# A change to a kernel

A Trainium2 kernel in raw Bass. Each change is traced through the code before it is run; then its result is given, and at the end why.

## The inputs

From the reference program:

~~~python
kernel_name = 'mk_macaron_d1_jaxref_r4_acb5e0'
_drawn_inputs = setup_inputs
def setup_inputs(seed: int=0):
    np.random.seed(seed)
    _w = jnp.asarray
    def _L0_attn_setup():
        import jax, jax.numpy as jnp
        import numpy as np
        B, S, D, H = (2, 512, 256, 16)
        DK = D // H
        NEG = -65504.0
        key = jax.random.key(seed)
        ks = jax.random.split(key, 5)
        scale = 1.0 / np.sqrt(D)
        return {'x': jax.random.normal(ks[0], (B, S, D), dtype=jnp.float32), 'W_q': jax.random.normal(ks[1], (D, D), dtype=jnp.float32) * scale, 'W_k': jax.random.normal(ks[2], (D, D), dtype=jnp.float32) * scale, 'W_v': jax.random.normal(ks[3], (D, D), dtype=jnp.float32) * scale, 'W_o': jax.random.normal(ks[4], (D, D), dtype=jnp.float32) * scale}
    _L0_attn_in = _L0_attn_setup()
    def _L0_ffn_setup():
        import jax, jax.numpy as jnp
        import numpy as np
        B, S, D = (4, 1024, 256)
        H = 1024
        RH = 256
        E = 16
        K = 2
        NS = 1
        def _swiglu(x, w1, w2, w3):
            return jax.nn.silu(x @ w1) * (x @ w2) @ w3
        key = jax.random.key(seed)
        ks = jax.random.split(key, 9)
        s = 0.02
        return {'x': jax.random.normal(ks[0], (B, S, D), dtype=jnp.float32), 'router_w': jax.random.normal(ks[1], (D, E), dtype=jnp.float32) * s, 'expert_bias': jnp.zeros((E,), dtype=jnp.float32), 'shared_w1': jax.random.normal(ks[2], (NS, D, H), dtype=jnp.float32) * s, 'shared_w2': jax.random.normal(ks[3], (NS, D, H), dtype=jnp.float32) * s, 'shared_w3': jax.random.normal(ks[4], (NS, H, D), dtype=jnp.float32) * s, 'routed_w1': jax.random.normal(ks[5], (E, D, RH), dtype=jnp.float32) * s, 'routed_w2': jax.random.normal(ks[6], (E, D, RH), dtype=jnp.float32) * s, 'routed_w3': jax.random.normal(ks[7], (E, RH, D), dtype=jnp.float32) * s}
    _L0_ffn_in = _L0_ffn_setup()
    _d = {'L0_attn_x': _L0_attn_in['x'], 'L0_attn_W_q': _L0_attn_in['W_q'], 'L0_attn_W_k': _L0_attn_in['W_k'], 'L0_attn_W_v': _L0_attn_in['W_v'], 'L0_attn_W_o': _L0_attn_in['W_o'], 'L0_ffn_router_w': _L0_ffn_in['router_w'], 'L0_ffn_expert_bias': _L0_ffn_in['expert_bias'], 'L0_ffn_shared_w1': _L0_ffn_in['shared_w1'], 'L0_ffn_shared_w2': _L0_ffn_in['shared_w2'], 'L0_ffn_shared_w3': _L0_ffn_in['shared_w3'], 'L0_ffn_routed_w1': _L0_ffn_in['routed_w1'], 'L0_ffn_routed_w2': _L0_ffn_in['routed_w2'], 'L0_ffn_routed_w3': _L0_ffn_in['routed_w3']}
    _x0 = _d['L0_attn_x']
    _d['L0_attn_x'] = jax.random.normal(jax.random.fold_in(jax.random.key(seed), 1), (8, 512, 256), dtype=_x0.dtype)
    del _x0
    return _d
def setup_inputs(seed=0):
    import zlib
    import numpy as np
    out = dict(_drawn_inputs(seed))
    spreads = {'L0_ffn_expert_bias': (0.0, 0.54)}
    factors = {'L0_ffn_router_w': 5.86,
     'L0_ffn_routed_w1': 4.339,
     'L0_ffn_routed_w2': 4.295,
     'L0_ffn_routed_w3': 4.292}
    for name, (base, spread) in spreads.items():
        noise = np.random.default_rng([zlib.crc32(name.encode()), seed]).standard_normal(out[name].shape)
        drawn = base * np.exp(spread * noise) if base else spread * noise
        out[name] = jnp.asarray(drawn.astype(out[name].dtype))
    for name, factor in factors.items():
        out[name] = (out[name] * factor).astype(out[name].dtype)
    return out
~~~

## The kernel

This version passes the check below. Parts that the changes do not touch are left out, as marked.

~~~python
import math
from contextlib import ExitStack
import concourse.bass as bass
from concourse import mybir
P = 128
F32 = mybir.dt.float32
F32R = mybir.dt.float32r
BF16 = mybir.dt.bfloat16
I32 = mybir.dt.int32
U32 = mybir.dt.uint32
ALU = mybir.AluOpType
ACT = mybir.ActivationFunctionType
AX = mybir.AxisListType
CT = 4
CHUNK = CT * P
EPS = 1e-5
TOPK = 2
class Shapes:
    def __init__(self, x, router_w, shared_w1, routed_w1):
        self.B, self.S, self.D = x.shape
# ... lines 21 to 29 left out
        most = (self.T * TOPK + self.E * (P - 1)) // P
        self.NB = -(-most // 4) * 4
        assert self.S == CHUNK and self.D % P == 0 and self.RH == self.D
class Mem:
# ... lines 34 to 41 left out
    def sems(self, name, n):
        return [self.sem(f"{name}{i}") for i in range(n)]
def setup(nc, z, g, dram):
    with ExitStack() as ctx:
# ... lines 46 to 51 left out
        def _(pool):
# ... lines 53 to 58 left out
            done(nc.gpsimd.affine_select(out=g.ident[:], in_=g.ident[:], compare_op=ALU.not_equal, fill=1.0,
                                         base=0, pattern=[[-1, P]], channel_multiplier=1))
            done(nc.gpsimd.memset(g.before[:], 1.0))
            done(nc.gpsimd.affine_select(out=g.before[:], in_=g.before[:], compare_op=ALU.is_gt, fill=0.0,
                                         base=0, pattern=[[1, P]], channel_multiplier=-1))
            done(nc.gpsimd.memset(g.ones[:], 1.0))
            done(nc.gpsimd.memset(g.zero[:], 0.0))
# ... lines 66 to 68 left out
            done(nc.gpsimd.iota(g.blk_i[:], pattern=[[1, z.NB]], base=0, channel_multiplier=0))
# ... lines 70 to 74 left out
        def _(sp):
# ... lines 76 to 80 left out
            load(g.rw[:], dram.router_w.rearrange("(k p) e -> p k e", p=P))
            load(g.bias[:], dram.expert_bias.rearrange("(o e) -> o e", o=1).to_broadcast([P, E]))
            sp.wait_ge(loaded, n)
def norm_first(nc, z, g, dram, x_src):
    with ExitStack() as ctx:
# ... lines 86 to 95 left out
        x_in = m.sems("x_in", 2)
# ... lines 97 to 105 left out
        xn_out = m.sems("xn_out", 2)
        block = ctx.enter_context(nc.Block())
        @block.sync
        def _(sp):
# ... lines 110 to 113 left out
            def store(c, c2, u, more):
                sp.wait_ge(normed, c + 1)
                sp.sem_inc(g.held, 1)
                sp.dma_start(dram.xn[bass.ds(c * CHUNK, CHUNK), :].rearrange("(t p) d -> p t d", p=P), xn[:, u]
                             ).then_inc(xn_out[u], 16)
                if more:
                    sp.wait_ge(x_in[u], c2 * 16 + 32)
                    sp.sem_inc(g.held, 1)
                    load(c + 4, u)
                sp.wait_ge(xnT_in, c + 1)
                sp.sem_inc(g.held, 1)
                sp.dma_start(dram.xnT[:, :, bass.ds(c * CHUNK, CHUNK)], xnT[:, u]).then_inc(xn_out[u], 16)
# ... lines 126 to 138 left out
        def _(dve):
            def tile(c, t):
                return x[:, bass.ds(c * (CT * z.D) + t * z.D, z.D)]
            def moments(c, c2, u):
# ... lines 143 to 146 left out
                dve.sem_inc(g.held, 1)
# ... lines 148 to 228 left out
def feed_forward(nc, z, g, dram, tag, x_src, fill, out):
    KD, KR, E, NT, RH = z.KD, z.KR, z.E, z.NT, z.RH
    TE = NT * E
    NB, NC = z.NB, z.NC
    BEHIND = NC - 3
    with ExitStack() as ctx:
# ... lines 235 to 239 left out
        def early(shape):
            at, n = used[0], math.prod(shape)
            used[0] += n
            axes = dict(zip("abc", shape))
            names = " ".join(axes)
            return ewf[:, at:at + n].rearrange(f"p ({names}) -> p {names}", **axes)
        raw12 = early([KD, 2, z.SH])
        raw3 = early([z.JS, z.D])
        sw12 = m.sb("sw12", [P, 2, KD, 2, z.SH], F32R)
        sw3 = m.sb("sw3", [P, 2, z.JS, z.D], F32R)
        rawx = m.sb("rawx", [P, KD, CHUNK])
        xparts = m.sb("xparts", [P, 2, 2, KD, CHUNK], F32R)
        xr = m.sb("xr", [P, 2, CT, z.D])
        sil = m.sb("sil", [P, 2, CHUNK])
        hid = m.sb("hid", [P, 2, CHUNK])
        hparts = m.sb("hparts", [P, 2, 2, CHUNK], F32R)
        score, sel, tmp, one1, one2 = (early([NT, E]) for _ in range(5))
        count, upto = early([E, NT]), early([E, NT])
        both = m.sb("both", [P, NT, E], BF16)
        top = m.sb("top", [P, 6, NT])
        small = m.sb("small", [P, 8, E])
        small_i = m.sb("small_i", [P, 2, E], I32)
        bexp = m.sb("bexp", [1, NB])
        bexp_i = m.sb("bexp_i", [1, NB], I32)
        slot_f = m.sb("slot_f", [P, NT, TOPK])
        xq = m.sb("xq", [P, 4, CT // 2, z.D])
        bcmp = early([NB, E])[0:1]
        xs = rawx[:].rearrange("p k (s d) -> p (k s) d", d=z.D)
        silr, hr = sil[:, 0].rearrange("p (s d) -> p s d", s=2), sil[:, 1].rearrange("p (s d) -> p s d", s=2)
        xsT, hrT = hid[:, 0].rearrange("p (s d) -> p s d", s=2), hid[:, 1].rearrange("p (s d) -> p s d", s=2)
        yr = xq[:, 0:2].rearrange("p u t d -> p (u t) d")
        assert used[0] <= E * KD * 2 * RH and KD * CHUNK == 4 * z.D and CHUNK == 2 * RH
        GS = 4
        GW = CT * TOPK * z.D
        yg = ewf[:, 0:GS * GW].rearrange("p (s t k d) -> p s t k d", s=GS, t=CT, k=TOPK)
        acc = ewf[:, GS * GW:GS * GW + 2 * CT * z.D].rearrange("p (u t d) -> p u t d", u=2, t=CT)
        xb0 = GS * GW + 2 * CT * z.D
        xb = ewf[:, xb0:xb0 + (NC - BEHIND) * CT * z.D].rearrange("p (u t d) -> p u t d", u=NC - BEHIND, t=CT)
        bank = [m.ps(f"bank{i}", [P, 512]) for i in range(8)]
        psA, psB = bank[0:2], bank[2:4]
        psO = [bank[4 + t // 2][:, (t % 2) * z.D:(t % 2 + 1) * z.D] for t in range(CT)]
        psR, psC = bank[6], bank[7]
        rUp, rTx, rTh, rY = bank[0:2], bank[2], bank[3], bank[4:6]
        sw_in = m.sems("sw_in", 6)
        w_hi = m.sem("w_hi")
        w_lo01 = m.sem("w_lo01")
        w_lo = m.sem("w_lo")
        ew_in = m.sem("ew_in")
        rawx_ld = m.sem("rawx_ld")
        x_hi = m.sem("x_hi")
        x_lo = m.sem("x_lo")
        xr_ld = m.sems("xr_ld", 2)
        sh_st = m.sems("sh_st", 2)
        scored = m.sem("scored")
        rt = m.sem("rt")
        picked = m.sem("picked")
        ranked = m.sem("ranked")
        placed = m.sem("placed")
        weighed = m.sem("weighed")
        a_done = m.sem("a_done")
        b_done = m.sem("b_done")
        s_done = m.sem("s_done")
        h_done = m.sem("h_done")
        h_hi = m.sem("h_hi")
        h_lo = m.sem("h_lo")
        o_done = m.sem("o_done")
        sh_done = m.sem("sh_done")
        xb_ld = m.sems("xb_ld", NC - BEHIND)
        xq_ld = m.sems("xq_ld", 4)
        scat = m.sems("scat", 4)
        all_scat = m.sem("all_scat")
        xs_ld = m.sems("xs_ld", 4)
        tx_done = m.sem("tx_done")
        xT_ev = m.sem("xT_ev")
        rup_done = m.sem("rup_done")
        rs_done = m.sem("rs_done")
        rh_done = m.sem("rh_done")
        th_done = m.sem("th_done")
        hT_ev = m.sem("hT_ev")
        dn_done = m.sem("dn_done")
# ... lines 320 to 326 stand in the diff
        block = ctx.enter_context(nc.Block())
        LAST = NB + 1
        def steps(eng, body):
            for r in range(4):
                body(0, r, lambda lag, n=r: 0 <= n - lag < NB)
            assert (NB // 4 - 2) % 3 == 0
            with eng.Fori(0, (NB // 4 - 2) // 3) as turn:
                for part in range(3):
                    for r in range(4):
                        body(turn * 3 + (part + 1), r, lambda lag: True)
            for n in range(NB - 4, LAST + 1):
                body(n // 4, n % 4, lambda lag, n=n: 0 <= n - lag < NB)
        def chunks_before(eng, body):
            for c in range(BEHIND):
                body(c, c // 2, c % 2, c == 0, False)
        def chunks_behind(eng, body):
            for c in range(BEHIND, NC):
                body(c, c // 2, c % 2, c == BEHIND, c == NC - 1)
        HALF = z.SH // 2
        cols = [(w, h) for h in range(2) for w in range(2)]
        PIECES = ([(raw12[:, :, w, h * HALF:(h + 1) * HALF], sw12[:, :, :, w, h * HALF:(h + 1) * HALF])
                   for w, h in cols]
                  + [(raw3[:, h * (z.JS // 2):(h + 1) * (z.JS // 2)], sw3[:, :, h * (z.JS // 2):(h + 1) * (z.JS // 2)])
                     for h in range(2)])
        @block.sync
        def _(sp):
            def load_x(c):
                sp.dma_start(rawx[:], dram.xnT[:, :, bass.ds(c * CHUNK, CHUNK)]).then_inc(rawx_ld, 16)
            def load_res(c, u):
                sp.dma_start(xr[:, u], x_src[bass.ds(c * CHUNK, CHUNK), :].rearrange("(t p) d -> p t d", p=P)
                             ).then_inc(xr_ld[u], 16)
            def store(c, u):
                sp.wait_ge(sh_done, c * 4 + 8)
                sp.sem_inc(g.held, 1)
                sp.dma_start(dram.sh[bass.ds(c * CHUNK, CHUNK), :].rearrange("(t p) d -> p t d", p=P), xr[:, u]
                             ).then_inc(sh_st[u], 16)
            load_x(0)
            wsrc = [w.rearrange("(k p) n -> p k n", p=P) for w in (dram.shared_w1, dram.shared_w2, dram.shared_w3)]
            for i, (w, h) in enumerate(cols):
                sp.dma_start(PIECES[i][0], wsrc[w][:, :, h * HALF:(h + 1) * HALF]).then_inc(sw_in[i], 16)
            for h in range(2):
                sp.dma_start(PIECES[4 + h][0], wsrc[2][:, h * (z.JS // 2):(h + 1) * (z.JS // 2), :]
                             ).then_inc(sw_in[4 + h], 16)
            load_res(0, 0)
            load_res(1, 1)
            sp.wait_ge(x_lo, 1)
            load_x(1)
            PER = E // (BEHIND - 1)
            assert PER * (BEHIND - 1) == E
            def load_expert(e):
                for dst, src in ((ew12[:, e, :, 0:RH], dram.routed_w1), (ew12[:, e, :, RH:], dram.routed_w2),
                                 (ew3[:, e], dram.routed_w3)):
                    sp.dma_start(dst, src[e].rearrange("(k p) n -> p k n", p=P)).then_inc(ew_in, 16)
            def fetch(q, r):
                sp.wait_ge(tx_done, q * 4 + r + 1)
                sp.sem_inc(g.held, 1)
                sp.dma_start(xs[:, r], dram.xs[bass.ds(q * (4 * P) + r * P, P), :]).then_inc(xs_ld[r], 16)
            def put(q, r):
                sp.wait_ge(y_done, q * 4 + r + 3)
                sp.sem_inc(g.held, 1)
                sp.dma_start(dram.ys[bass.ds(q * (4 * P) + r * P, P), :], yr[:, r]).then_inc(y_st[r], 16)
            for c in range(2, BEHIND + 1):
                sp.wait_ge(x_lo, c)
                load_x(c)
                if c == 2:
                    sp.wait_ge(weighed, 1)
                    sp.wait_ge(w_lo, 4)
                for e in range((c - 2) * PER, (c - 1) * PER):
                    load_expert(e)
                store(c - 2, c % 2)
                if c < BEHIND:
                    sp.wait_ge(sh_st[c % 2], c // 2 * 16)
                    load_res(c, c % 2)
            sp.wait_ge(x_lo, BEHIND + 1)
            sp.wait_ge(all_scat, 1)
            for r in range(4):
                fetch(0, r)
            store(BEHIND - 1, (BEHIND - 1) % 2)
            with sp.Fori(0, NB // 4 - 1) as q:
                for r in range(4):
                    fetch(q + 1, r)
                    put(q, r)
            for r in range(4):
                put(NB // 4 - 1, r)
            sp.wait_ge(tx_done, NB + 4)
            load_x(BEHIND + 1)
            for i in range(NC - BEHIND):
                sp.dma_start(xb[:, i], x_src[bass.ds((BEHIND + i) * CHUNK, CHUNK), :].rearrange("(t p) d -> p t d", p=P)
                             ).then_inc(xb_ld[i], 16)
            for u in range(2):
                sp.wait_ge(sh_st[u], 16 * ((BEHIND + 1 - u) // 2))
            def load_acc(c, u):
                sp.dma_start(acc[:, u], dram.sh[bass.ds(c * CHUNK, CHUNK), :].rearrange("(t p) d -> p t d", p=P)
                             ).then_inc(acc_ld[u], 16)
            def store_out(c, u, src):
                sp.dma_start(out[bass.ds(c * CHUNK, CHUNK), :].rearrange("(t p) d -> p t d", p=P), src
                             ).then_inc(out_st[u], 16)
            load_acc(0, 0)
            load_acc(1, 1)
            sp.wait_ge(x_lo, BEHIND + 2)
            load_x(BEHIND + 2)
            for c in range(BEHIND):
                sp.wait_ge(summed, c + 1)
                store_out(c, c % 2, acc[:, c % 2])
                if c + 2 < BEHIND:
                    sp.wait_ge(out_st[c % 2], c // 2 * 16 + 16)
                    load_acc(c + 2, c % 2)
            for c in range(BEHIND, NC):
                sp.wait_ge(summed, c + 1)
                sp.wait_ge(sh_done, c * CT + CT + 4)
                store_out(c, c % 2, xb[:, c - BEHIND])
            for r in range(4):
                sp.wait_ge(y_st[r], 16 * (NB // 4 + 1))
            for u in range(2):
                sp.wait_ge(out_st[u], 16 * (NC // 2))
        @block.gpsimd
        def _(pool):
            for i, (raw, parts) in enumerate(PIECES[2:]):
                pool.wait_ge(w_hi, i + 3)
                nc.gpsimd.tensor_tensor(parts[:, 1], raw, parts[:, 0], ALU.subtract).then_inc(w_lo, 1)
            HT = CT // 2
            NH = NT // HT
            def load(h):
                pool.dma_start(xq[:, h % 4], dram.xn[bass.ds(h * HT * P, HT * P), :].rearrange("(t p) d -> p t d", p=P)
                               ).then_inc(xq_ld[h % 4], 16)
            def send(h):
                pool.wait_ge(xq_ld[h % 4], 16 * (h // 4 + 1))
                pool.sem_inc(g.held, 1)
                for t in range(HT):
                    for k in range(TOPK):
                        at = TOPK * (h * HT + t) + k
                        nc.gpsimd.indirect_dma_start(
                            dram.xs, bass.IndirectOffsetOnAxis(ap=g.slot[:, at:at + 1], axis=0),
                            xq[:, h % 4, t, :], None).then_inc(scat[h % 4], 16)
            per = 16 * HT * TOPK
# ... lines 462 to 467 stand in the diff
            pool.sem_inc(g.held, 1)
            for h in range(NH):
                send(h)
                if h >= 1 and h + 3 < NH:
                    pool.wait_ge(scat[(h - 1) % 4], per * ((h - 1) // 4 + 1))
                    load(h + 3)
            for s in range(4):
                pool.wait_ge(scat[s], per * (NH // 4))
            pool.sem_inc(all_scat, 1)
            def gather(c):
                if c >= GS:
# ... lines 479 to 490 stand in the diff
            for c in range(NC):
                gather(c)
        @block.scalar
        def _(act):
            def split_x(c, u):
                act.wait_ge(rawx_ld, c * 16 + 16)
                nc.scalar.copy(xparts[:, u, 0], rawx[:]).then_inc(x_hi, 1)
            nc.scalar.activation(score.rearrange("p t e -> p (t e)"), g.logits[:], ACT.Sigmoid).then_inc(scored, 1)
            split_x(0, 0)
# ... lines 500 to 510 stand in the diff
                    act.wait_ge(a_done, n + 1)
                    nc.scalar.activation(sil[:, j % 2, :], psA[j % 2][:, :], ACT.Silu).then_inc(s_done, 1)
                    act.wait_ge(h_done, n + 3)
                    nc.scalar.copy(hparts[:, j % 2, 0], hid[:, j % 2]).then_inc(h_hi, 1)
                    if j == 2 and not last:
                        split_x(c + 1, 1 - u)
            chunks_before(act, chunk)
            act.sem_inc(xT_ev, 1)
            def step(q, r, has):
                i = q * 4 + r
                if has(0):
                    act.wait_ge(rup_done, i + 3)
                    nc.scalar.activation(silr[:, r % 2, :], rUp[r % 2][:, 0:RH], ACT.Silu).then_inc(rs_done, 1)
                if has(-1):
                    evacuate(i + 1, (r + 1) % 2)
            def evacuate(i, s):
                act.wait_ge(tx_done, i + 5)
                act.wait_ge(rup_done, i + 1)
                nc.scalar.copy(xsT[:, s, :], rTx[:, 0:KD * P]).then_inc(xT_ev, 1)
            evacuate(0, 0)
            steps(act, step)
            chunks_behind(act, chunk)
        @block.vector
        def _(dve):
            dve.sem_inc(h_done, 2)
            dve.sem_inc(sh_done, 4)
            n = [0]
            def link(ins):
                n[0] += 1
                ins.then_inc(rt, 1)
                dve.wait_ge(rt, n[0])
            v = nc.vector
            over_t = lambda a: a.rearrange("p (o e) -> p o e", o=1).to_broadcast([P, NT, E])
            over_e = lambda a: a.rearrange("p (t o) -> p t o", o=1).to_broadcast([P, NT, E])
            def low_x(u, c):
                dve.wait_ge(x_hi, c + 1)
                v.tensor_tensor(xparts[:, u, 1], rawx[:], xparts[:, u, 0], ALU.subtract).then_inc(x_lo, 1)
            def largest(k):
                link(v.tensor_reduce(top[:, k, :], sel, AX.X, ALU.max))
                link(v.tensor_tensor(tmp, sel, over_e(top[:, k, :]), ALU.is_equal))
            def first_of(k, one):
                link(v.tensor_tensor(tmp, tmp, over_t(g.rev[:]), ALU.mult))
                link(v.tensor_reduce(top[:, 2 + k, :], tmp, AX.X, ALU.max))
                link(v.tensor_tensor(one, over_t(g.rev[:]), over_e(top[:, 2 + k, :]), ALU.is_equal))
            def biased():
                dve.wait_ge(scored, 1)
                link(v.tensor_tensor(sel, score, over_t(g.bias[:]), ALU.add))
                largest(0)
            def without_first():
                link(v.scalar_tensor_tensor(sel, one1, -3.0e38, sel, ALU.mult, ALU.add))
                largest(1)
            def second():
                first_of(1, one2)
                link(v.tensor_tensor(both[:], one1, one2, ALU.add))
                dve.sem_inc(picked, 1)
            def gates(k, one):
                link(v.tensor_tensor(tmp, score, one, ALU.mult))
                link(v.tensor_reduce(top[:, 4 + k, :], tmp, AX.X, ALU.add))
                link(v.tensor_scalar(g.gate[:, :, k], top[:, 4 + k, :], 0.5, None, ALU.mult))
            def tile_counts():
                dve.wait_ge(ranked, 1)
                link(v.tensor_copy(count, psC[:, :].rearrange("p (t e) -> p e t", e=E)))
                link(v.tensor_tensor_scan(upto.rearrange("p e t -> p (e t)"), g.keep[:].rearrange("p e t -> p (e t)"),
                                          count.rearrange("p e t -> p (e t)"), 0.0, ALU.mult, ALU.add))
            def expert_blocks():
                link(v.tensor_scalar(small[:, 0, :], upto[:, :, NT - 1], float(P - 1), None, ALU.add))
                link(v.tensor_copy(small_i[:, 0, :], small[:, 0, :]))
                link(v.tensor_single_scalar(small_i[:, 1, :], small_i[:, 0, :], int(math.log2(P)),
                                            ALU.logical_shift_right))
                link(v.tensor_copy(small[:, 1, :], small_i[:, 1, :]))
                link(v.memset(small[:, 2, :], 1.0))
                link(v.tensor_tensor_scan(small[:, 3, :], small[:, 2, :], small[:, 1, :], 0.0, ALU.mult, ALU.add))
                link(v.tensor_tensor(small[:, 4, :], small[:, 3, :], small[:, 1, :], ALU.subtract))
                link(v.tensor_scalar(small[:, 5, :], small[:, 4, :], float(P), None, ALU.mult))
            def ranks():
                link(v.tensor_tensor(upto, upto, count, ALU.subtract))
                link(v.tensor_tensor(upto, upto, small[:, 5, :].rearrange("p (e o) -> p e o", o=1)
                                     .to_broadcast([P, E, NT]), ALU.add))
                link(v.tensor_tensor(sel, psR[:, :].rearrange("p (t e) -> p t e", e=E),
                                     upto.rearrange("p e t -> p t e"), ALU.add))
            def slots():
                for k, one in enumerate((one1, one2)):
                    link(v.tensor_tensor(tmp, sel, one, ALU.mult))
                    link(v.tensor_reduce(slot_f[:, :, k], tmp, AX.X, ALU.add))
                link(v.tensor_copy(g.slot[:], slot_f[:].rearrange("p t k -> p (t k)")))
                dve.sem_inc(placed, 1)
            def block_experts():
                link(v.tensor_tensor(bcmp, small[0:1, 3, :].rearrange("p (o e) -> p o e", o=1).to_broadcast([1, NB, E]),
                                     g.blk[0:1, :].rearrange("p (b o) -> p b o", o=1).to_broadcast([1, NB, E]),
                                     ALU.is_le))
                link(v.tensor_reduce(bexp[:], bcmp, AX.X, ALU.add))
                link(v.tensor_scalar(bexp[:], bexp[:], float(E - 1), None, ALU.min))
                link(v.tensor_copy(bexp_i[:], bexp[:]))
            def residual(c):
                if c < BEHIND:
                    dve.wait_ge(xr_ld[c % 2], c // 2 * 16 + 16)
                    rows = xr[:, c % 2]
                else:
                    dve.wait_ge(xb_ld[c - BEHIND], 16)
                    if c == NC - 1:
                        dve.wait_ge(summed, NC)
                    rows = xb[:, c - BEHIND]
                for t in range(CT):
                    if t % 2 == 0:
                        dve.wait_ge(o_done, c * CT + t + 2)
                    v.scalar_tensor_tensor(rows[:, t, :], psO[t], 0.5, rows[:, t, :],
                                           ALU.mult, ALU.add).then_inc(sh_done, 1)
            def routing(n):
                if n == 0:
                    biased()
                elif n == 1:
                    first_of(0, one1)
                elif n == 2:
                    without_first()
                elif n == 3:
                    second()
                elif n == 5:
                    tile_counts()
                elif n == 6:
                    expert_blocks()
                elif n == 7:
                    ranks()
                elif n == 9:
                    slots()
                elif n == 10:
                    block_experts()
                elif n in (11, 12):
                    gates(n - 11, (one1, one2)[n - 11])
                    if n == 12:
                        dve.sem_inc(weighed, 1)
            def chunk(c, c2, u, fresh, last):
                for j in range(z.JS):
                    n = c * z.JS + j
                    dve.wait_ge(s_done, n + 1)
                    dve.wait_ge(b_done, n + 1)
                    v.tensor_tensor(hid[:, j % 2], sil[:, j % 2, :], psB[j % 2][:, :], ALU.mult).then_inc(h_done, 1)
                    dve.wait_ge(h_hi, n + 1)
                    v.tensor_tensor(hparts[:, j % 2, 1], hid[:, j % 2], hparts[:, j % 2, 0], ALU.subtract
                                    ).then_inc(h_lo, 1)
                    if j == 0 and not fresh:
                        residual(c - 1)
                    if j == 3 and not last:
                        low_x(1 - u, c + 1)
                    if c < 2:
                        routing(n)
                    if (n - BEHIND * z.JS) in COMBINE_AT:
                        combine(*COMBINE_AT[n - BEHIND * z.JS])
            FIRST_HALF = [3, 6, 8, 11, 14, 16, 19, 22]
            COMBINE_AT = {FIRST_HALF[c] + k: (c, k) for c in range(NC) for k in range(TOPK)}
            def combine(c, k):
                base = acc[:, c % 2] if c < BEHIND else xb[:, c - BEHIND]
                if k == 0:
                    if c < BEHIND:
                        dve.wait_ge(acc_ld[c % 2], c // 2 * 16 + 16)
                    else:
# ... lines 666 to 672 stand in the diff
                    ins = v.scalar_tensor_tensor(base[:, t, :], yg[:, c % GS, t, k, :],
                                                 g.gate[:, c * CT + t:c * CT + t + 1, k], base[:, t, :],
                                                 ALU.mult, ALU.add)
                    if k == 0:
                        ins.then_inc(mid, 1)
                if k == 1:
                    ins.then_inc(summed, 1)
            low_x(0, 0)
            for i, (raw, parts) in enumerate(PIECES[:2]):
                dve.wait_ge(w_hi, i + 1)
                v.tensor_tensor(parts[:, 1], raw, parts[:, 0], ALU.subtract).then_inc(w_lo01, 1)
            chunks_before(dve, chunk)
            residual(BEHIND - 1)
            dve.sem_inc(rh_done, 2)
            dve.sem_inc(hT_ev, 1)
            dve.sem_inc(y_done, 2)
            for r in range(4):
                dve.sem_inc(y_st[r], 16)
            def step(q, r, has):
                i = q * 4 + r
                if has(1):
                    dve.wait_ge(th_done, i)
                    v.tensor_copy(hrT[:, (r - 1) % 2, :], rTh[:, 0:KR * P]).then_inc(hT_ev, 1)
                if has(0):
                    dve.wait_ge(rs_done, i + 1)
                    v.tensor_tensor(hr[:, r % 2, :], silr[:, r % 2, :], rUp[r % 2][:, RH:2 * RH], ALU.mult
                                    ).then_inc(rh_done, 1)
                if has(2):
                    s = (r - 2) % 4
                    dve.wait_ge(dn_done, i - 1)
                    dve.wait_ge(y_st[s], (q * 16 if r < 2 else q * 16 + 16))
                    v.tensor_copy(yr[:, s, :], rY[r % 2][:, 0:z.D]).then_inc(y_done, 1)
            steps(dve, step)
            chunks_behind(dve, chunk)
            residual(NC - 1)
        @block.tensor
        def _(pe):
            pe.sem_inc(tx_done, 4)
            pe.sem_inc(rup_done, 2)
            def rank():
                pe.wait_ge(picked, 1)
                marks = both[:].rearrange("p t e -> p (t e)")
                pe.matmul(psR[:, 0:TE], g.before[:, :], marks, start=True, stop=True)
                pe.matmul(psC[:, 0:TE], g.ones[:, :], marks, start=True, stop=True).then_inc(ranked, 1)
            def up(c, u, j, first):
                n = c * z.JS + j
                pe.wait_ge(h_done, n + 1)
                for w, ps, sem in ((0, psA, a_done), (1, psB, b_done)):
                    if first and j == 0:
                        pe.wait_ge(w_lo01, w + 1)
                    if first and j == z.JS // 2:
                        pe.wait_ge(w_lo, w + 1)
                    i = 0
                    for wp, xp in ((0, 0), (0, 1), (1, 0)):
                        for k in range(KD):
                            ins = pe.matmul(ps[j % 2][:, :], sw12[:, wp, k, w, j * P:(j + 1) * P], xparts[:, u, xp, k, :],
                                            start=(i == 0), stop=(i == 3 * KD - 1))
                            i += 1
                    ins.then_inc(sem, 1)
            def down(c, j, first):
                n = c * z.JS + j
                if first and j % (z.JS // 2) == 0:
                    pe.wait_ge(w_lo, 3 + j // (z.JS // 2))
                pe.wait_ge(h_hi, n + 1)
                for t in range(CT):
                    if j == 0 and t % 2 == 0:
                        pe.wait_ge(sh_done, c * CT + t + 2)
                    for wp in range(2):
                        pe.matmul(psO[t], hparts[:, j % 2, 0, t * P:(t + 1) * P], sw3[:, wp, j, :],
                                  start=(j == 0 and wp == 0 and t % 2 == 0), stop=False, skip_group_check=True)
                pe.wait_ge(h_lo, n + 1)
                for t in range(CT):
                    ins = pe.matmul(psO[t], hparts[:, j % 2, 1, t * P:(t + 1) * P], sw3[:, 0, j, :],
                                    start=False, stop=(j == z.JS - 1), skip_group_check=True)
                    if j == z.JS - 1:
                        ins.then_inc(o_done, 1)
            def chunk(c, c2, u, fresh, last):
                pe.wait_ge(x_lo, c + 1)
                for j in range(z.JS):
                    up(c, u, j, fresh)
# ... lines 753 to 764 left out
            def turn_x(q, r):
# ... lines 766 to 768 left out
                for k in range(KD):
                    ins = pe.transpose(rTx[:, k * P:(k + 1) * P], xs[:, r, k * P:(k + 1) * P], g.ident[:, :])
# ... lines 771 to 807 left out
            pe.wait_ge(rh_done, NB + 2)
            pe.wait_ge(xT_ev, NB + 1)
            pe.wait_ge(hT_ev, NB + 1)
            pe.wait_ge(y_done, NB + 2)
# ... lines 812 to 815 left out
def residents(nc, z, ctx):
    m = Mem(nc, ctx)
    g = Names()
    g.held = m.sem("held")
    g.filled = m.sem("filled")
    g.zero = m.sb("zero", [P, z.D])
# ... lines 822 to 824 left out
    g.before = m.sb("before", [P, P], BF16)
# ... lines 826 to 830 left out
    g.blk_i = m.sb("blk_i", [P, z.NB], I32)
    g.blk = m.sb("blk", [P, z.NB])
    g.keep = m.sb("keep", [P, z.E, z.NT])
    g.logits = m.sb("logits", [P, z.NT * z.E])
    g.slot = m.sb("slot", [P, z.NT * TOPK], U32)
    g.gate = m.sb("gate", [P, z.NT, TOPK])
    return g
def scratch(nc, z):
# ... lines 839 to 844 left out
    d.xs = nc.dram_tensor("rows_by_slot", [z.NB * P, z.D], F32).ap()
    d.ys = nc.dram_tensor("outputs_by_slot", [z.NB * P, z.D], F32).ap()
    return d
def attention(nc, z, g, dram):
    KD, E, D = z.KD, z.E, z.D
# ... lines 850 to 895 left out
    with ExitStack() as ctx:
# ... lines 897 to 940 left out
        x1_ld = m.sems("x1_ld", 2)
# ... lines 942 to 948 left out
        aux_full = m.sems("aux_full", RINGX)
        aux_free = m.sems("aux_free", RINGX)
        laid = m.sems("laid", KEEP)
        s1_done = m.sem("s1_done")
        mx_done = m.sem("mx_done")
        max_ld = m.sems("max_ld", 2)
# ... lines 955 to 959 left out
        o_ld = m.sems("o_ld", 2)
# ... lines 961 to 987 left out
        def _(sp):
            def load_x1(c):
                sp.dma_start(x1[:, c % 2], rows(dram.x1, c)).then_inc(x1_ld[c % 2], 16)
            def load_res(c):
                sp.dma_start(xres[:], rows(dram.x1, c)).then_inc(xr_ld, 16)
            def lay_out(G):
# ... lines 994 to 1007 left out
                for a in range(2):
                    at = 64 * a + 3 * DK
                    put(q[at:at + 1].rearrange("o p (x n) -> o (p x) n", n=D),
                        g.zero[0:1, :].rearrange("p (o d) -> p o d", o=1).to_broadcast([1, 4, D]))
# ... lines 1012 to 1033 left out
            for i, w in enumerate((dram.W_q, dram.W_k, dram.W_v)):
                sp.dma_start(wraw[:, :, i], w.rearrange("(k p) n -> p k n", p=P)).then_inc(w_in, 16)
            load_x1(1)
            sp.dma_start(wo[:], dram.W_o.rearrange("(k p) n -> p k n", p=P)).then_inc(wo_in, 16)
            load_res(0)
            sp.wait_ge(cleared, 5)
            for s in range(KEEP):
                for h in range(HG):
                    at = 64 * (h % 2) + 3 * DK
                    sp.dma_start(kT[at:at + 1, s, h, :].bitcast(F32).rearrange("o (x n) -> o x n", n=D),
                                 onef[0:1, :].rearrange("p (o d) -> p o d", o=1).to_broadcast([1, 2, D])
                                 ).then_inc(ones_in, 16)
            for i in ROUNDS:
                c, gr = i // NG, i % NG
                for s in range(UN):
# ... lines 1049 to 1053 left out
                    if gr == 0 and s == 3 and 0 <= c - 2 < NB_:
                        for k in range(KD):
                            sp.wait_ge(*gone("turn2", (c - 2, k)))
                        sp.dma_start(dram.xnT[:, :, bass.ds((c - 2) * CHUNK, CHUNK)], xnT2[:]).then_inc(xnT2_st, 16)
                    if s == AT_PROJ and proj_of(i, s) is not None:
                        lay_out(i + 2)
                    if gr == 3 and s == 6 and 0 <= c - 1 < NB_:
                        sp.wait_ge(normed2, c)
                        sp.dma_start(rows(dram.xn, c - 1), xn2[:]).then_inc(xn2_st, 16)
                    if s == AT_VALUES + 2 and 0 <= i - 1 < TG:
                        take_out(i - 1)
                    if gr == 2 and s == 10 and 0 <= c - 1 < NB_:
                        for u in range(2):
                            sp.wait_ge(*gone("out", (c - 1, u)))
                        sp.dma_start(rows(dram.x2, c - 1), xres[:]).then_inc(x2_st, 16)
# ... lines 1069 to 1077 left out
        def _(pool):
            p = nc.gpsimd
            def cut(G, n):
# ... lines 1081 to 1084 left out
                pool.sem_inc(g.held, 1)
                own = pT[:, i % SLOTS, 0:heads * w].rearrange("p (h x) -> p h x", h=heads)[:, :, 0:P]
                p.affine_select(out=own, in_=own, compare_op=ALU.is_ge, fill=0.0,
# ... lines 1088 to 1102 left out
            done(p.affine_select(out=identb[:], in_=identb[:], compare_op=ALU.not_equal, fill=1.0,
                                 base=0, pattern=[[-1, P]], channel_multiplier=1))
            done(p.memset(maskq[:], 0.0))
            done(p.affine_select(out=maskq[:], in_=maskq[:], compare_op=ALU.is_ge, fill=MASK,
                                 base=0, pattern=[[0, HG], [-1, P]], channel_multiplier=1))
            pool.sem_inc(consts, 1)
# ... lines 1109 to 1180 left out
        def _(dve):
            v = nc.vector
            def moments(i, src, count, var):
# ... lines 1184 to 1186 left out
                dve.sem_inc(g.held, 1)
# ... lines 1188 to 1431 left out
def macaron_kernel(nc, x, W_q, W_k, W_v, W_o, router_w, expert_bias, shared_w1, shared_w2, shared_w3,
# ... lines 1433 to 1435 left out
    dram = scratch(nc, z)
    dram.router_w, dram.expert_bias = router_w, expert_bias
    dram.shared_w1, dram.shared_w2, dram.shared_w3 = shared_w1[0], shared_w2[0], shared_w3[0]
    dram.routed_w1, dram.routed_w2, dram.routed_w3 = routed_w1, routed_w2, routed_w3
    dram.W_q, dram.W_k, dram.W_v, dram.W_o = W_q, W_k, W_v, W_o
    x_flat = x.rearrange("b s d -> (b s) d")
    with ExitStack() as ctx:
        g = residents(nc, z, ctx)
        with nc.cleanup_on_exit():
            setup(nc, z, g, dram)
            norm_first(nc, z, g, dram, x_flat)
            feed_forward(nc, z, g, dram, "f1_", x_flat, True, dram.x1)
        attention(nc, z, g, dram)
        feed_forward(nc, z, g, dram, "f2_", dram.x2, False, out.rearrange("b s d -> (b s) d"))
# ... lines 1450 to 1469 left out
~~~

## The check

Each version is built for the chip and then run in the instruction-level simulator with its race detector on. The run must end, and the outputs must be finite and agree with the reference within bounds. A version can fail by a data race, a semaphore race, a deadlock, NaN or inf, wrong values, a read of memory that it has not written, or a refusal by the build. The simulator fills memory that was never written with NaN and refuses most reads of bytes that still belong to an earlier tile.

## Change 1, to the kernel above

~~~diff
--- before.py
+++ after.py
@@ -320,7 +320,7 @@
         y_done = m.sem("y_done")
         y_st = m.sems("y_st", 4)
         acc_ld = m.sems("acc_ld", 2)
-        y_ld = m.sems("y_ld", GS)
+        y_ld = m.sems("y_ld", 2 * GS)
         mid = m.sem("mid")
         summed = m.sem("summed")
         out_st = m.sems("out_st", 2)
@@ -462,6 +462,10 @@
             for h in range(4):
                 load(h)
             if fill:
+                for b0 in range(0, NB, 8):
+                    pool.dma_start(dram.xs[b0 * P:(b0 + 8) * P, :].rearrange("(b p) d -> p b d", p=P),
+                                   g.zero[:].rearrange("p (o d) -> p o d", o=1).to_broadcast([P, 8, z.D])
+                                   ).then_inc(g.filled, 16)
                 pool.wait_ge(g.filled, 16 * (NB // 8))
                 pool.sem_inc(g.held, 1)
             pool.wait_ge(placed, 1)
@@ -479,12 +483,15 @@
                     pool.wait_ge(summed, c - (GS - 1))
                     pool.sem_inc(g.held, 1)
                 for t in range(CT):
+                    if t % HT == 0 and c > 0:
+                        pool.wait_ge(y_ld[2 * ((c - 1) % GS) + t // HT], per * ((c - 1) // GS + 1))
+                        pool.sem_inc(g.held, 1)
                     for k in range(TOPK):
                         at = TOPK * (c * CT + t) + k
                         nc.gpsimd.indirect_dma_start(
                             yg[:, c % GS, t, k, :], None, dram.ys,
                             bass.IndirectOffsetOnAxis(ap=g.slot[:, at:at + 1], axis=0)
-                        ).then_inc(y_ld[c % GS], 16)
+                        ).then_inc(y_ld[2 * (c % GS) + t // HT], 16)
             for r in range(4):
                 pool.wait_ge(y_st[r], 16 * (NB // 4 + 1))
                 pool.sem_inc(g.held, 1)
@@ -500,11 +507,6 @@
             for i, (raw, parts) in enumerate(PIECES):
                 act.wait_ge(sw_in[i], 16)
                 nc.scalar.copy(parts[:, 0], raw).then_inc(w_hi, 1)
-            if fill:
-                for b0 in range(0, NB, 8):
-                    act.dma_start(dram.xs[b0 * P:(b0 + 8) * P, :].rearrange("(b p) d -> p b d", p=P),
-                                  g.zero[:].rearrange("p (o d) -> p o d", o=1).to_broadcast([P, 8, z.D])
-                                  ).then_inc(g.filled, 16)
             def chunk(c, c2, u, fresh, last):
                 for j in range(z.JS):
                     n = c * z.JS + j
@@ -666,7 +668,8 @@
                         dve.wait_ge(xb_ld[c - BEHIND], 16)
                         if c < NC - 1:
                             dve.wait_ge(sh_done, c * CT + CT + 4)
-                    dve.wait_ge(y_ld[c % GS], (c // GS + 1) * (16 * CT * TOPK))
+                    for b in range(2):
+                        dve.wait_ge(y_ld[2 * (c % GS) + b], 16 * (CT // 2) * TOPK * (c // GS + 1))
                 else:
                     dve.wait_ge(mid, c * CT + CT)
                 for t in range(CT):
~~~

### Trace

1. The diff, hunk by hunk.
 - `y_ld = m.sems("y_ld", 2 * GS)`: the gather semaphores go from 4 to 8.
 - Pool, under `if fill:`: ten-block zeroing DMAs from `g.zero` into `dram.xs` now stand before the existing wait on `g.filled`.
 - Pool, `gather(c)`: before `t = 0` and `t = HT` with `c > 0`, a wait on a half of chunk `c - 1`, then an increment of `g.held`. Each gather increments `y_ld[2 * (c % GS) + t // HT]`.
 - Scalar: the fill loop is removed.
 - Vector, `combine`: one wait on `y_ld[c % GS]` becomes two waits on the halves.

2. Sizes. T = 8*512 = 4096, so NT = 32 and NC = 8. With E = 16, `most` = (8192 + 16*127)//128 = 10224//128 = 79, rounded up to NB = 80. The assertion on steps gives (20 - 2) % 3 = 0, which agrees. BEHIND = 5, GS = 4, CT = 4, HT = 2, TOPK = 2, `per` = 16*2*2 = 64.

3. Number of semaphores. Adding up `feed_forward`: the lists sw_in 6, xr_ld 2, sh_st 2, xb_ld 3, xq_ld 4, scat 4, xs_ld 4, y_st 4, acc_ld 2, y_ld 8 and out_st 2, plus the single ones, make about 74. The Trainium skill's overview gives 256 per NeuronCore. Growth of four is small.

4. The fill: shapes and operands. The loop takes b0 = 0, 8, ..., 72, which is ten DMAs. The first writes rows 0 to 1023, a middle one (b0 = 40) rows 5120 to 6143, the last rows 9216 to 10239 of `[NB * P, D]` = 10240 rows, so all rows are covered and none exceeded. Destination `p b d` is [128, 8, 256]; the source is `g.zero` [128, 256] with a step-0 middle dimension, [128, 8, 256]. Partition stays in dim 0 and the dtype is fp32 on both sides, so there is no cast. A repeated source is allowed by the DMA page of the Trainium skill; the destination names each element once. The operands are the removed ones, on another queue.

5. The fill: who writes `g.zero`? `done(nc.gpsimd.memset(g.zero[:], 0.0))` in `setup`, whose block ends before `norm_first` and `feed_forward` open theirs. The bytes are written before the read.

6. The fill: order against the scatters. Could a scatter land before a zero and be lost? Having both on the Pool queue orders nothing by itself, since DMAs of one queue are not ordered at completion. The line `pool.wait_ge(g.filled, 16 * (NB // 8))` asks 160, and ten DMAs of 16 give exactly 160, so it passes only when every fill has fully landed. Then follow `held`, the wait on `placed`, and `send`. Since the total is asked, partial counts of several DMAs cannot meet it early. Closed by that wait.

7. The fill: progress. Does Pool now hold something up that others need? Pool's earlier work is the four subtractions, waiting `w_hi` 3 to 6; Scalar raises `w_hi` from `sw_in` alone, so `w_lo` reaches 4 before the fills. The loads `load(0..3)` into `xq` are issued before the fills and have their own semaphores. The wait on `g.filled` was already there, and nothing in the fill waits on another engine. Descriptor volume: each fill has 1024 rows of 1 KiB, about 64 per engine per side, against 16 for a load of `xq`. The hang page warns about too many descriptors for the Pool carveout, but gives no count that a DMA of this size passes; the risk is noted as a small remaining one.

8. The scalar queue without its fill. The removed block had no waits, so the Scalar queue loses none with it. Next comes `chunk`, whose waits on `a_done` and `h_done` are unchanged. With `fill` False in the second pass, neither fill nor wait on `g.filled` is issued, so `xs` keeps finite rows from the first pass.

9. Gather counts, first trips. c = 0: no new wait; t = 0, 1 send 4 gathers to `y_ld[0]` (64), t = 2, 3 send 4 to `y_ld[1]` (64). c = 1: before t = 0, `y_ld[0]` >= 64*(0 + 1); before t = 2, `y_ld[1]` >= 64; both are met by gathers already issued. Increments go to `y_ld[2]` and `y_ld[3]`.

10. Middle and last trips. c = 4: `summed` >= 1, then `y_ld[6]` and `y_ld[7]` >= 64, the halves of chunk 3. Increments bring `y_ld[0]`, `y_ld[1]` to 128. c = 5: the wait is on `y_ld[0]`, `y_ld[1]` >= 64*(4//4 + 1) = 128, right. c = 7: `y_ld[4]`, `y_ld[5]` >= 64*(6//4 + 1) = 128; increments bring `y_ld[6]`, `y_ld[7]` to 128. Every threshold equals the whole of what has been issued on that semaphore.

11. Vector side. `combine(c, 0)` waits on both halves at 16*2*2*(c//4 + 1): 64 for c = 0..3, 128 for c = 4..7. Both halves hold all CT*TOPK = 8 gathers of the chunk, so the read of `yg[:, c % GS, t, k, :]` for k = 0 and, later in the same queue, for k = 1 is covered.

12. Could a second-generation increment meet a first-generation wait? `gather(c)` for c >= 4 first asks `summed` >= c - 3, and `summed` rises at the last instruction of `combine(c - 4, 1)`, after Vector's waits for that generation. Pool's own wait on generation one for chunk c - 4 stands in `gather(c - 3)`, earlier on the Pool queue. Both waiters are past before the semaphore rises again, and the same `summed` wait guards the overwriting of the `yg` slot.

13. A cycle between Pool and Vector? `gather(4)` needs `summed` 1, which needs `combine(0)`, which needs gathers of chunk 0 plus `acc_ld`, independent of later gathers. The new Pool waits concern only DMAs Pool has already issued, so they complete without Vector. The same pattern holds at c = 7, needing `summed` 4 from chunk 3. No cycle closes.

14. The other added lines. `per` and `HT` are bound in the Pool body above `gather`; `gather` runs after that. Each new wait is followed by `pool.sem_inc(g.held, 1)` before the DMA, matching the surrounding lines. At the end, Vector's waits for c = 4..7 drain all eight semaphores, so no gather outlives the block.

15. Weighing. No fault was found. The riskiest new access is the Pool-issued zeroing of `dram.xs` beside the scatters, closed by the full-count wait of 160 on `g.filled`; next is the reuse of `y_ld`, closed by the wait on `summed`. A builder limit on Pool descriptors remains the main doubt. The forecast is that the version passes.

Verdict before the run: it passes the check (chance of passing: 88 in 100).

### Result

The version passed the check. It also gave the right result on a Trainium2 chip.

## Why change 1 passed

A near version failed with a semaphore race:

~~~text
SemaphoreRace: Pool (I-1189) waits for semaphore $179 f1_y_ld0 >= 64, which can be met by Pool (I-1166) (incremented it to 16), Pool (I-1169) (incremented it to 32), Pool (I-1172) (incremented it to 48), Pool (I-1175) (incremented it to 64) and also by Pool (I-1178) (incremented it to 80), Pool (I-1181) (incremented it to 96), Pool (I-1184) (incremented it to 112), Pool (I-1187) (incremented it to 128): on hardware the wait may pass after either.
~~~

From that version to this one:

~~~diff
--- before.py
+++ after.py
@@ -321,5 +321,5 @@
         y_st = m.sems("y_st", 4)
         acc_ld = m.sems("acc_ld", 2)
-        y_ld = m.sems("y_ld", GS)
+        y_ld = m.sems("y_ld", 2 * GS)
         mid = m.sem("mid")
         summed = m.sem("summed")
@@ -485,6 +485,5 @@
                 for t in range(CT):
                     if t % HT == 0 and c > 0:
-                        pool.wait_ge(y_ld[(c - 1) % GS],
-                                     (c - 1) // GS * (16 * CT * TOPK) + per * (t // HT + 1))
+                        pool.wait_ge(y_ld[2 * ((c - 1) % GS) + t // HT], per * ((c - 1) // GS + 1))
                         pool.sem_inc(g.held, 1)
                     for k in range(TOPK):
@@ -493,5 +492,5 @@
                             yg[:, c % GS, t, k, :], None, dram.ys,
                             bass.IndirectOffsetOnAxis(ap=g.slot[:, at:at + 1], axis=0)
-                        ).then_inc(y_ld[c % GS], 16)
+                        ).then_inc(y_ld[2 * (c % GS) + t // HT], 16)
             for r in range(4):
                 pool.wait_ge(y_st[r], 16 * (NB // 4 + 1))
@@ -670,5 +669,6 @@
                         if c < NC - 1:
                             dve.wait_ge(sh_done, c * CT + CT + 4)
-                    dve.wait_ge(y_ld[c % GS], (c // GS + 1) * (16 * CT * TOPK))
+                    for b in range(2):
+                        dve.wait_ge(y_ld[2 * (c % GS) + b], 16 * (CT // 2) * TOPK * (c // GS + 1))
                 else:
                     dve.wait_ge(mid, c * CT + CT)
~~~

The easiest place to break is the added wait in `gather`, placed between gathers still in flight. Here each half of a chunk has its own semaphore, `y_ld[2 * (c % GS) + t // HT]`, which receives 2*2 gathers of 16, so 64 per generation. At c = 1, t = 0 Pool waits for `y_ld[0]` at 64, and chunk 0's first half is all that has been issued on it; at c = 5 it waits for 128, again everything issued.

The near version put all eight gathers of chunk 0 on `y_ld[0]`, 128 in all, and at c = 1 waited for `per * (t // HT + 1)` = 64. The message names that pair: I-1189 waits for 64, which I-1166 to I-1175 can meet and I-1178 to I-1187 can meet too. The rule is in the message and in the Trainium skill's DMA page: gathers in flight together complete in no fixed order, and a partial count on a semaphore they share does not tell which bytes landed.

Reuse is kept right by `pool.wait_ge(summed, c - (GS - 1))`: `summed` rises after Vector's waits on that generation. Vector reads `yg` only after waiting for both halves. The moved fill is closed by `pool.wait_ge(g.filled, 16 * (NB // 8))`, 160 for ten DMAs.

The trace in hindsight. The forecast was right. Steps 9, 10 and 12 decided it: every Pool threshold equals all that has been issued on its semaphore, and `summed` parts the two generations. Step 1's "ten-block zeroing DMAs" is false: each DMA covers eight blocks, and there are ten of them. Step 7's "from `sw_in` alone" is false: on the Scalar queue `split_x(0, 0)` first waits for `rawx_ld` at 16. Neither touches the verdict. On the descriptor doubt of step 7, the chip run settles that these fills complete there.

To carry over. When waits are added between DMAs that share a semaphore, check that each threshold equals everything issued on that semaphore so far, or that every increment beyond it is ordered after the counted ones; otherwise the uncounted DMAs can meet it, and the waited batch needs that order or its own semaphore.
